# A change to a kernel

A Trainium2 kernel in raw Bass. Each change is traced through the code before it is run; then its result is given, and at the end why.

## The inputs

From the reference program:

~~~python
kernel_name = 'mk_seq_preln_d2_jaxref_r8_c55f4f'
~~~

The reference program's inputs, by name, type and shape:

~~~text
L0_attn_x: float32 [4, 1024, 128]
L0_attn_Wq: float32 [128, 128]
L0_attn_bq: float32 [128]
L0_attn_Wk: float32 [128, 128]
L0_attn_bk: float32 [128]
L0_attn_Wv: float32 [128, 128]
L0_attn_bv: float32 [128]
L0_attn_Wo: float32 [128, 128]
L0_attn_bo: float32 [128]
L0_ffn_W1: float32 [8, 128, 512]
L0_ffn_b1: float32 [8, 512]
L0_ffn_W2: float32 [8, 512, 128]
L0_ffn_b2: float32 [8, 128]
L0_ffn_Wr: float32 [128, 8]
L0_ffn_br: float32 [8]
L0_ffn_gamma: float32 [128]
L0_ffn_beta: float32 [128]
L1_attn_W_qkv: float32 [384, 128]
L1_attn_b_qkv: float32 [384]
L1_attn_W_out: float32 [128, 128]
L1_attn_b_out: float32 [128]
L1_ffn_gate_w: float32 [8, 128]
L1_ffn_w_gate: float32 [8, 128, 176]
L1_ffn_w_up: float32 [8, 128, 176]
L1_ffn_w_down: float32 [8, 176, 128]
L1_ffn_sw_gate: float32 [128, 352]
L1_ffn_sw_up: float32 [128, 352]
L1_ffn_sw_down: float32 [352, 128]
~~~

## The kernel

This version passes the check below. Parts that the changes do not touch are left out, as marked.

~~~python
from contextlib import ExitStack
import numpy as np
import concourse.bass as bass
from concourse import mybir
ALU = mybir.AluOpType
ACT = mybir.ActivationFunctionType
AX = mybir.AxisListType.X
F32 = mybir.dt.float32
BF16 = mybir.dt.bfloat16
I32 = mybir.dt.int32
U32 = mybir.dt.uint32
P = 128
B, SEQ, D = 4, 1024, 128
# ... lines 14 to 16 left out
IB = SEQ // P
CT = 4
CW = CT * P
# ... lines 20 to 105 left out
def setup(nc, k, inp, ln0):
    freed = []
    with ExitStack() as ctx:
# ... lines 109 to 138 left out
        def _(sp):
            for b in range(B):
                sp.dma_start(k.x[:, b * IB:(b + 1) * IB, :], xv[:, b * IB:(b + 1) * IB, :]).then_inc(x_in[b], 16)
# ... lines 142 to 180 left out
        def _(dve):
# ... lines 182 to 188 left out
            for b in range(B):
                dve.wait_ge(x_in[b], 16)
                for t in range(b * IB, (b + 1) * IB):
# ... lines 192 to 439 left out
                        mm = pe.matmul(v_ps[c % VB][:, t, :], rows(t), k.wv[layer][:, :], start=True, stop=True)
                    mm.then_inc(v_done, 1)
                if lead:
                    pe.wait_ge(cov_v, COV_V * b + 2)
                    pe.wait_ge(qcq_s, b * CB + 1)
                    pe.matmul(work_ps[:, D:D + 1], k.wk[1][:, :], mean_x[:, :], start=True, stop=True)
                    pe.matmul(work_ps[:, 0:D], gram_x[:, :], k.wk[1][:, :], start=True, stop=True).then_inc(cov_p, 1)
                    pe.wait_ge(cov_v, COV_V * b + 5)
                    pe.matmul(gramw_ps[:, :], k.wk[1][:, :], gram_w[:, :], start=True, stop=True).then_inc(cov_p, 1)
                    pe.wait_ge(cov_v, COV_V * b + 6)
                    pe.transpose(work_ps[0:H, 0:D], mean_bd[:, 0, :], k.ident[:, :]).then_inc(cov_p, 1)
                    pe.wait_ge(cov_v, COV_V * b + 8)
                    pe.matmul(work_ps[:, 0:D], mean_bdT[:, :], mean_bdT[:, :], start=True, stop=True).then_inc(cov_p, 1)
                    pe.wait_ge(cov_v, COV_V * b + 9)
                    for c in range(CB):
                        n = b * CB + c
                        pe.wait_ge(qcq_s, n + 1)
                        pe.wait_ge(q_s, CB + n + 1)
                        pe.matmul(work_ps[:, :], cov[:, :], qf[c][:, :], start=True, stop=True).then_inc(y_s, 1)
                        pe.wait_ge(est_v, 2 * n + 1)
                        pe.wait_ge(qcq_s, n + 2)
                        for t in range(CT):
                            pe.matmul(est_ps[:, t, 0:H], qcq[:, t * P:(t + 1) * P], k.head_of[:, :], start=True, stop=True)
                            mm = pe.matmul(est_ps[:, t, H:2 * H], qf[c][:, t * P:(t + 1) * P], mean_bd[:, 1, :], start=True, stop=True)
                        mm.then_inc(est_s, 1)
        @block.sync
        def _(sp):
            for c in range(CB):
                sp.nop().then_inc(stored[c], 1)
            def store(b):
                for c in range(CB):
                    n = b * CB + c
                    cols = slice(c * CW, (c + 1) * CW)
                    done = SPLITS * CB + SPLITS * n + SPLITS
                    sp.wait_ge(v_s, VB + n + 1)
                    sp.dma_start(k.v_rows[layer][bass.ds(n * CW, CW), :].rearrange("(t p) d -> p t d", p=P), vst[c][:, :, :]).then_inc(stored[c], 16)
                    sp.wait_ge(qsplit, done)
                    for s in range(SPLIT):
                        sp.dma_start(k.q_parts[s, bass.ds(b * D, D), cols], qp[c][:, s, :]).then_inc(stored[c], 16)
                    sp.wait_ge(ksplit, done)
                    for s in range(SPLIT):
                        sp.dma_start(k.k_parts[s, bass.ds(b * D, D), cols], kp[c][:, s, :]).then_inc(stored[c], 16)
            if layer == 0:
                def fill(x):
                    for rows, odd in ((slice(64, P), 0), (slice(0, 64), 1)):
                        cols = slice((2 * x + odd) * 2 * SEQ, (2 * x + odd + 1) * 2 * SEQ)
                        for dst, const in ((k.qs, k.fill[0]), (k.ks, k.fill[1])):
                            sp.dma_start(dst[rows, cols], const[rows, :]).then_inc(blank_s[x], 16)
                fill(0)
                store(0)
                fill(1)
                store(1)
                fill(2)
                store(2)
                fill(3)
                store(3)
                sp.wait_ge(blank_s[1], 64)
                load_pass0(sp, k, 1)
                sp.wait_ge(blank_s[2], 64)
                sp.wait_ge(blank_s[3], 64)
            else:
                with sp.Fori(0, B) as b:
                    store(b)
            for c in range(CB):
                sp.wait_ge(stored[c], free(B))
def load_pass0(queue, k, x):
    at_x = slice(x * G0 * HD, (x + 1) * G0 * HD)
    first = (x % 4) * (G0 * SEQ)
    pair_of = lambda part, e: part.rearrange("(e d a) t -> e d (a t)", e=2, a=2)[e:e + 1]
    pairs_of = lambda part, e: part.rearrange("y (e d a) t -> y e d (a t)", e=2, a=2)[:, e]
    arrived = k.kq_in[x % 2]
    for e in range(2):
        cols = slice(first + e * 2 * SEQ, first + (e + 1) * 2 * SEQ)
        for u, n in ((0, 3), (1, 3), (2, 2)):
            at = 64 * e + u * SPLIT * HD
            queue.dma_start(k.qs[at:at + n * HD, cols], pair_of(k.q_parts[u, at_x, :], e).broadcast_to([n, HD, 2 * SEQ])).then_inc(arrived, 16)
            queue.dma_start(k.ks[at:at + n * HD, cols], pairs_of(k.k_parts[0:n, at_x, :], e)).then_inc(arrived, 16)
        at = 64 * (1 - e)
        queue.dma_start(k.qs[at:at + HD, cols], pair_of(k.q_parts[2, at_x, :], e)).then_inc(arrived, 16)
        queue.dma_start(k.ks[at:at + HD, cols], pair_of(k.k_parts[2, at_x, :], e)).then_inc(arrived, 16)
# ... lines 520 to 531 stand in the diff
            return ctx.enter_context(nc.semaphore(f"a0_{name}"))
        def sb(name, shape, dt=F32):
            return ctx.enter_context(nc.sbuf_tensor(f"a0_{name}", shape, dt))
        qs, ks = k.qs, k.ks
        vst = sb("vst", [P, 2, IB, G * HD])
        vx = sb("vx", [P, IB, G * 32])
        mx, top = sb("mx", [P, 2, G * IB]), sb("top", [P, G * IB])
        parts, left = sb("parts", [G * IB, SPLIT, P], BF16), sb("left", [G * IB, P])
        den16, rec16 = sb("den16", [P, 2, 16]), sb("rec16", [P, 2, 16])
        eT = sb("eT", [P, 4, G, CW])
        num, rden = sb("num", [P, 2, CW]), sb("rden", [P, 2, CW])
        S = [ctx.enter_context(nc.psum_tensor(f"a0_S{i}", [P, CW], F32)) for i in range(4)]
        ST = [ctx.enter_context(nc.psum_tensor(f"a0_ST{i}", [P, CW], F32)) for i in range(2)]
        O = [ctx.enter_context(nc.psum_tensor(f"a0_O{i}", [P, CW], F32)) for i in range(2)]
        ones_s, v_in, max_in, packed_s = (sem(x) for x in ("ones", "v_in", "max_in", "packed"))
        kq_in = k.kq_in
        score_s, max_s, turn_s, part_s = sem("score"), sem("max"), sem("turn"), sem("part")
        sturn_s, e_done, pv, oc, ctx_s, vx_s = (sem(x) for x in ("sturn", "exp", "pv", "o_copied", "ctx", "vx"))
        den_in, rec_s, rden_in = sem("den_in"), sem("rec"), sem("rden_in")
        block = ctx.enter_context(nc.Block())
        def run(slot, lead=None):
            for p in range(-AHEAD, 0):
                slot(None, p)
            for p in range(NB_):
                slot(0, p)
            with lead.Fori(1, ITERS - 2) as it:
                for p in range(NB_):
                    slot(it, p)
            for it in (ITERS - 2, ITERS - 1):
                for p in range(NB_):
# ... lines 562 to 572 stand in the diff
        def topped(it, p, at):
            if it is None:
                return 0 if p == at - NA else None
            if p != at or (isinstance(it, int) and it + 1 >= ITERS):
                return None
# ... lines 578 to 584 stand in the diff
        DMAS_Q, DMAS_MAX, DMAS_REC = LOADS0, 2 * SPLIT, G + 1
        col = lambda j: (j % 2 * 2 + j // 2) * SEQ
        PARTS = 5
        @block.sync
        def _(sp):
            def load_v(x):
                sp.dma_start(vst[:, bass.ds(x % 2, 1), :, :].rearrange("p o i c -> p (o i) c"),
                             k.v_rows[0][bass.ds((x // 4) * SEQ, SEQ), bass.ds((x % 4) * (G * HD), G * HD)].rearrange("(i p) c -> p i c", p=P)).then_inc(v_in, 16)
            def store_max(x):
                sp.wait_ge(part_s, PARTS * x + PARTS)
                for s in range(SPLIT):
                    for e in range(2):
                        at = (HD if e else STACK) + s
                        sp.dma_start(qs[at:at + 1, half(x) + e * 2 * SEQ:half(x) + (e + 1) * 2 * SEQ].rearrange("o (c q) -> o c q", q=P),
                                     parts[16 * e:16 * e + 16, s, :]).then_inc(max_in, 16)
            def step(it):
                if it + 3 < ITERS:
                    sp.wait_ge(score_s, NA * it + (AHEAD + 2))
                    load_pass0(sp, k, it + 3)
                if it + 1 < ITERS:
                    sp.wait_ge(vx_s, 2 * it + 1)
                    load_v(it + 1)
                    store_max(it + 1)
            load_v(0)
            sp.wait_ge(kq_in[0], 16 * DMAS_Q)
            load_pass0(sp, k, 2)
            store_max(0)
            for it in range(ITERS):
                step(it)
            sp.wait_ge(max_in, 16 * DMAS_MAX * ITERS)
            sp.wait_ge(v_in, 16 * ITERS)
        @block.tensor
        def _(pe):
            def turn(x):
                pe.wait_ge(part_s, PARTS * x + 1)
                pe.transpose(S[0][0:G * IB, 3 * P:4 * P], top[:, :], k.ident[:, :]).then_inc(turn_s, 1)
            def slot(it, p):
                x, r, na = max_piece(it, p)
                if x is None and topped(it, p, TURNAT) is not None:
                    turn(topped(it, p, TURNAT))
                if x is not None and p % 2 == 0:
                    i, j0, lo, hi = A[r]
                    if r == 0:
                        pe.wait_ge(kq_in[x % 2], 16 * DMAS_Q * (x // 2 + 1))
# ... lines 629 to 634 stand in the diff
                        rows = slice(64 * (j % 2), 64 * (j % 2) + 64)
                        mm = pe.matmul(S[j][:, 0:hi - lo], qs[rows, half(x) + col(j) + i * P:half(x) + col(j) + (i + 1) * P],
                                       ks[rows, half(x) + col(j) + lo:half(x) + col(j) + hi], start=True, stop=not diag)
                        if not diag:
                            mm.then_inc(score_s, 1)
                    if diag:
                        for j in (j0, j0 + 1):
                            pe.matmul(S[j][:, hi - lo - P:hi - lo], k.ident_b[:, :], k.causal_b[:, :],
                                      start=False, stop=True).then_inc(score_s, 1)
                if live(it):
                    hf, kb, lo, hi = GROUPS[p // G]
                    j = p % G
                    if p == 0:
                        pe.wait_ge(max_in, 16 * DMAS_MAX * (it + 1))
                    if not (isinstance(it, int) and it == 0 and p < 2):
                        pe.wait_ge(e_done, it * NB_ + (p - 1))
                    diag = lo == kb * P
                    mm = pe.matmul(ST[p % 2][:, 0:hi - lo], ks[:, half(it) + col(j) + kb * P:half(it) + col(j) + (kb + 1) * P],
                                   qs[:, half(it) + col(j) + lo:half(it) + col(j) + hi], start=True, stop=not diag)
                    if diag:
                        mm = pe.matmul(ST[p % 2][:, 0:P], k.causal_b[:, :], k.ident_b[:, :], start=False, stop=True)
                    mm.then_inc(sturn_s, 1)
                xv = it if p >= PV_LAG else before(it)
                if live(xv) and (p - PV_LAG) % G == 0:
                    gi = ((p - PV_LAG) % NB_) // G
                    hf, kb, lo, hi = GROUPS[gi]
                    pe.wait_ge(e_done, xv * NB_ + (G * gi + G))
                    if gi == 0:
                        pe.wait_ge(vx_s, 2 * xv + 1)
                    if hf == 1 and kb == IB // 2:
                        pe.wait_ge(vx_s, 2 * xv + 2)
                    if gi in (0, FIRST_HALF) and not (isinstance(xv, int) and xv == 0):
                        pe.wait_ge(oc, 2 * xv - (1 if gi == 0 else 0))
                    for j in range(G):
                        mm = pe.matmul(O[hf][32 * j:32 * j + 32, lo - hf * CW:hi - hf * CW], vx[:, kb, 32 * j:32 * j + 32],
                                       eT[:, gi % 4, j, 0:hi - lo], start=(kb == 0), stop=(kb == (hf + 1) * IB // 2 - 1))
                    mm.then_inc(pv, 1)
            for it, ps in [(None, range(-AHEAD, 0))] + [(it, range(NB_)) for it in range(ITERS)] + [(ITERS, range(NB_ // 2))]:
                for p in ps:
                    slot(it, p)
        @block.scalar
        def _(act):
            def slot(it, p):
                if live(it):
                    hf, kb, lo, hi = GROUPS[p // G]
                    gi = p // G
                    act.wait_ge(sturn_s, it * NB_ + (p + 1))
                    if p % G == 0 and not (isinstance(it, int) and it == 0 and gi < 4):
                        act.wait_ge(pv, it * NG + (gi - 3))
                    act.activation(eT[:, gi % 4, p % G, 0:hi - lo], ST[p % 2][:, 0:hi - lo], ACT.Exp, scale=SCALE0).then_inc(e_done, 1)
            for p in range(NB_):
                slot(0, p)
            with act.Fori(1, ITERS) as it:
                for p in range(NB_):
                    slot(it, p)
        @block.gpsimd
        def _(pool):
            vxv = vx[:, :, :].rearrange("p i (j c) -> p i j c", c=32)
            def copy_v(x, part):
                src = vst[:, bass.ds(x % 2, 1), part * IB // 2:(part + 1) * IB // 2, :].rearrange("p o i c -> p (o i) c")
                pool.tensor_copy(vxv[:, part * IB // 2:(part + 1) * IB // 2, :, 0:HD],
                                 src.rearrange("p i (j d) -> p i j d", d=HD)).then_inc(vx_s, 1)
            def normalize(x, hf):
                if hf == 0 and not (isinstance(x, int) and x < 4):
                    pool.wait_ge(packed_s, 16 * G * (x - 3))
                pool.wait_ge(rden_in, 16 * DMAS_REC * (2 * x + hf + 1))
                pool.tensor_tensor(ctxT[:, bass.ds(x % 4, 1), hf * CW:(hf + 1) * CW].rearrange("p o t -> p (o t)"),
                                   num[:, hf, :], rden[:, hf, :], ALU.mult).then_inc(ctx_s, 1)
            def gather(x, hf):
                pool.wait_ge(oc, 2 * x + hf + 1)
                pool.dma_start(den16[:, hf, :], num[HD::32, hf, :].rearrange("j (b c) -> j b c", c=16)).then_inc(den_in, 16)
            def spread(x, hf):
                pool.wait_ge(rec_s, 2 * x + hf + 1)
                pool.wait_ge(ctx_s, 2 * x + hf + 1)
                pool.dma_start(k.den_rows[hf].rearrange("j (b c) -> (j b) c", c=16), rec16[:, hf, :]).then_inc(rden_in, 16)
                pool.wait_ge(rden_in, 16 * (DMAS_REC * (2 * x + hf) + 1))
                for j in range(G):
                    pool.dma_start(rden[32 * j:32 * j + HD, hf, :], k.den_rows[hf, j:j + 1, :].broadcast_to([HD, CW])).then_inc(rden_in, 16)
            def pack(x):
                pool.wait_ge(ctx_s, 2 * x + 3)
                if x > 0:
                    pool.wait_ge(packed_s, 16 * G * x)
                for j in range(G):
                    h = (x % 4) * G + j
                    pool.dma_start(packed[h * HD:(h + 1) * HD, (x // 4) * SEQ:(x // 4 + 1) * SEQ],
                                 ctxT[32 * j:32 * j + HD, x % 4, :]).then_inc(packed_s, 16)
            def step(it):
                if it > 0:
                    pool.wait_ge(pv, NG * it)
                    copy_v(it, 1)
                    gather(it - 1, 1)
                    spread(it - 1, 1)
                gather(it, 0)
                if it > 0:
                    normalize(it - 1, 1)
                    pack(it - 1)
                if it + 1 < ITERS:
                    pool.wait_ge(v_in, 16 * it + 32)
                    pool.wait_ge(pv, NG * it + 8)
                    copy_v(it + 1, 0)
                spread(it, 0)
                normalize(it, 0)
            pool.memset(vx[:, :, :], 0.0).then_inc(ones_s, 1)
            pool.memset(rden[:, :, :], 1.0).then_inc(ctx_s, 1)
            pool.wait_ge(ones_s, 1)
            pool.memset(vxv[:, :, :, HD:HD + 1], 1.0).then_inc(ones_s, 1)
            pool.wait_ge(ones_s, 2)
            pool.wait_ge(v_in, 16)
            copy_v(0, 0)
            copy_v(0, 1)
            for it in range(ITERS):
                step(it)
            gather(ITERS - 1, 1)
            spread(ITERS - 1, 1)
            normalize(ITERS - 1, 1)
            pack(ITERS - 1)
            pool.wait_ge(packed_s, 16 * G * ITERS)
        @block.vector
        def _(dve):
            dve.memset(mx[:, 1, :], GONE)
            dve.drain()
            def slot(it, p):
                x = topped(it, p, TOPAT)
                if x is not None:
                    dve.wait_ge(max_s, NA * x + NA)
                    if not (isinstance(x, int) and x == 0):
                        dve.wait_ge(turn_s, x)
                    dve.tensor_tensor(top[:, :], mx[:, 0, :], mx[:, 1, :], ALU.max).then_inc(part_s, 1)
                turned = S[0][0:G * IB, 3 * P:4 * P]
                x = topped(it, p, TURNAT + 1)
                if x is not None:
                    dve.wait_ge(part_s, PARTS * x + 2)
                    dve.scalar_tensor_tensor(left[:, :], turned, -1.0, parts[:, 0, :], ALU.mult, ALU.subtract).then_inc(part_s, 1)
                x, r, na = max_piece(it, p)
                if x is not None:
                    i, j, lo, hi = A[r]
                    dve.wait_ge(score_s, na + 1)
                    if r == 0 and not (it is None and x == 0):
                        dve.wait_ge(part_s, PARTS * x - (PARTS - 1))
                    dve.tensor_reduce(mx[:, lo // CW, col(j) // P + i:col(j) // P + i + 1], S[j][:, 0:hi - lo], AX, ALU.max).then_inc(max_s, 1)
                x = topped(it, p, TURNAT)
                if x is not None:
                    dve.wait_ge(turn_s, x + 1)
                    if not (isinstance(x, int) and x == 0):
                        dve.wait_ge(max_in, 16 * DMAS_MAX * x)
                    dve.tensor_scalar(parts[:, 0, :], turned, -1.0, None, ALU.mult).then_inc(part_s, 1)
                x = topped(it, p, TURNAT + 2)
                if x is not None:
                    dve.wait_ge(part_s, PARTS * x + 3)
                    dve.tensor_copy(parts[:, 1, :], left[:, :]).then_inc(part_s, 1)
                x = topped(it, p, TURNAT + 3)
                if x is not None:
                    dve.wait_ge(part_s, PARTS * x + 4)
                    dve.tensor_tensor(parts[:, 2, :], left[:, :], parts[:, 1, :], ALU.subtract).then_inc(part_s, 1)
                for at, hf, y in ((COPY1, 1, before(it)), (COPY0, 0, it)):
                    if p == at and live(y):
                        dve.wait_ge(pv, NG * y + (FIRST_HALF if hf == 0 else NG))
                        if not (isinstance(y, int) and y == 0):
                            dve.wait_ge(ctx_s, 2 * y + hf)
                        dve.tensor_copy(num[:, hf, :], O[hf][:, :]).then_inc(oc, 1)
                for at, hf, y in ((RDEN1, 1, before(it)), (RDEN0, 0, it)):
                    if p == at and live(y):
                        dve.wait_ge(den_in, 16 * (2 * y + hf + 1))
                        if not (isinstance(y, int) and y == 0):
                            dve.wait_ge(rden_in, 16 * DMAS_REC * (2 * y + hf - 1))
                        dve.reciprocal(rec16[:, hf, :], den16[:, hf, :]).then_inc(rec_s, 1)
            run(slot, dve)
def out_project(nc, k, layer, ctx_all):
    with ExitStack() as ctx:
        def sem(name):
            return ctx.enter_context(nc.semaphore(f"o{layer}_{name}"))
        def sb(name, shape, dt=F32):
            return [ctx.enter_context(nc.sbuf_tensor(f"o{layer}_{name}{c}", shape, dt)) for c in range(CB)]
        def ps(name, shape):
            return [ctx.enter_context(nc.psum_tensor(f"o{layer}_{name}{c}", shape, F32)) for c in range(CB)]
        c_in, cT = sb("c_in", [P, CT, D]), sb("cT", [D, CW])
        cT_ps, y_ps = ps("cT_ps", [D, CW]), ps("y_ps", [P, CT, D])
        c_s, turned, cT_s, y_s, x_s, bias_s = (sem(x) for x in ("c", "turned", "cT", "y", "x", "bias"))
        block = ctx.enter_context(nc.Block())
        @block.gpsimd
        def _(pool):
            with pool.Fori(0, B) as b:
                for c in range(CB):
                    n = b * CB + c
                    pool.wait_ge(turned, n + 1)
                    quads = ctx_all[:, :, :].rearrange("p t d -> p (t d)").rearrange("p (b g i e) -> p b i g e", b=B, g=H // 4, i=IB)
                    pool.tensor_copy(c_in[c][:, :, :].rearrange("p t (g e) -> p t g e", g=H // 4),
                                     quads[:, bass.ds(b, 1), c * CT:(c + 1) * CT].rearrange("p o i g e -> p (o i) g e")).then_inc(c_s, 1)
                    x = k.x[:, bass.ds(n * CT, CT), :]
                    pool.tensor_tensor(x, x, k.bo_all[layer][:, :].rearrange("p (o d) -> p o d", o=1).broadcast_to([P, CT, D]), ALU.add).then_inc(bias_s, 1)
        @block.tensor
        def _(pe):
            for c in range(CB):
                pe.nop().then_inc(turned, 1)
                pe.nop().then_inc(y_s, 1)
            with pe.Fori(0, B) as b:
                for c in range(CB):
                    n = b * CB + c
                    pe.wait_ge(c_s, n + 1)
                    pe.wait_ge(cT_s, n + 1)
                    for t in range(CT):
                        mm = pe.transpose(cT_ps[c][:, t * P:(t + 1) * P], c_in[c][:, t, :], k.ident[:, :])
                    mm.then_inc(turned, 1)
                for c in range(CB):
                    n = b * CB + c
                    pe.wait_ge(cT_s, CB + n + 1)
                    pe.wait_ge(x_s, n + 1)
                    for t in range(CT):
                        mm = pe.matmul(y_ps[c][:, t, :], cT[c][:, t * P:(t + 1) * P], k.wo[layer][:, :], start=True, stop=True)
                    mm.then_inc(y_s, 1)
        @block.scalar
        def _(act):
            for c in range(CB):
                act.nop().then_inc(cT_s, 1)
            with act.Fori(0, B) as b:
                for c in range(CB):
                    n = b * CB + c
                    act.wait_ge(turned, CB + n + 1)
                    act.wait_ge(y_s, n + 1)
                    act.activation(cT[c][:, :], cT_ps[c][:, :], ACT.Copy).then_inc(cT_s, 1)
        @block.vector
        def _(dve):
            for c in range(CB):
                dve.nop().then_inc(x_s, 1)
            with dve.Fori(0, B) as b:
                for c in range(CB):
                    n = b * CB + c
                    dve.wait_ge(bias_s, n + 1)
                    dve.wait_ge(y_s, CB + n + 1)
                    at = bass.ds(n * CT, CT)
                    dve.tensor_tensor(k.x[:, at, :], y_ps[c][:, :, :], k.x[:, at, :], ALU.add).then_inc(x_s, 1)
def attention1(nc, k, search, ctx_all):
    UN, QU, GU = 64, 16, 8
    ITERS, TOTAL = NT * H // UN, NT * H
    QUADS, GROUPS = TOTAL // 4, TOTAL // 8
    PAIRS, PAIR = B * H // 4, 4 * IB
# ... lines 871 to 876 left out
    with ExitStack() as ctx:
# ... lines 878 to 883 left out
        v = sb("v", [P, 2, IB, 4 * (HD + 1)])
# ... lines 885 to 916 left out
        S = [ctx.enter_context(nc.psum_tensor(f"a1_S{i}", [P, SEQ], F32)) for i in range(2)]
# ... lines 918 to 937 left out
        PV_PARTS = ((0, 3), (3, 6), (6, IB))
# ... lines 939 to 947 left out
        def _(sp):
# ... lines 949 to 960 left out
            def store_max(q):
# ... lines 962 to 964 left out
                m, i = q // IB, q % IB
                rows = qs[STACK:ROWS, m % 2 * 4 * SEQ:(m % 2 + 1) * 4 * SEQ].rearrange("s (h i g r) -> s h i g r", h=4, i=IB, g=4)
# ... lines 967 to 971 left out
            sp.dma_start(ks[STACK:ROWS, :].rearrange("s (h t) -> s h t", t=P),
                         ones_b[:, :].rearrange("s (o t) -> s o t", o=1).broadcast_to([SPLIT, 8 * IB, P])).then_inc(ones_in, 16)
# ... lines 974 to 977 left out
            for m in range(PAIRS):
                for i in range(IB):
                    store_max(m * IB + i)
# ... lines 981 to 984 left out
                    if i == 4 and 0 < m < PAIRS - 1:
                        sp.wait_ge(pv, IB * m + 1)
# ... lines 987 to 990 left out
        def _(pe):
# ... lines 992 to 994 left out
            def slot(it, h):
                n = lagged(it, h, 0, UN, TOTAL)
                if n is not None:
# ... lines 998 to 1001 left out
                    for lo in range(0, SEQ, CW):
                        mm = pe.matmul(S[h % 2][:, lo:lo + CW], qs[0:STACK, tile(h):tile(h) + P], ks[0:STACK, base(h) + lo:base(h) + lo + CW],
                                       start=True, stop=True)
                    mm.then_inc(s_done, 1)
                for piece, (kb0, kb1) in enumerate(PV_PARTS):
# ... lines 1007 to 1016 left out
                    for kb in range(kb0, kb1):
                        for j in range(4):
                            mm = pe.matmul(O[32 * j:32 * j + HD + 1, :], v[:, h0 // PAIR, kb, j * (HD + 1):(j + 1) * (HD + 1)],
                                           eT[:, h0 % RING + j, kb * P:(kb + 1) * P], start=(kb == 0), stop=(kb == IB - 1))
                    if kb1 == IB:
# ... lines 1022 to 1031 left out
                if lagged(it, h, OTL, UN, TOTAL) is not None and ends(h, OTL):
# ... lines 1033 to 1036 left out
                    pe.wait_ge(checked, min(latest, GROUPS) if isinstance(it, int) else latest)
                    pe.transpose(OT[:, 0:P], oT[((h - OTL) // 4) % 2][:, :], k.ident[:, :]).then_inc(ot, 1)
                if lagged(it, h, TURN, UN, TOTAL) is not None:
# ... lines 1040 to 1047 left out
                    for kb in range(IB):
                        block_of = slice(kb * P, (kb + 1) * P)
                        pe.matmul(ST[:, block_of], ks[:, base(hl) + kb * P:base(hl) + (kb + 1) * P], qs[:, tile(hl):tile(hl) + P], start=True, stop=False)
# ... lines 1051 to 1359 left out
def experts0(nc, k, inp, packed, ln1):
    UPS, MS = FC0 * CB, 2 * B
    with ExitStack() as ctx:
# ... lines 1363 to 1400 left out
        with nc.Block() as block:
# ... lines 1402 to 1476 left out
            def _(act):
                def deviation(b):
                    act.wait_ge(var_s, b + 1)
                    act.activation(std[:, b * IB:(b + 1) * IB], var[:, b * IB:(b + 1) * IB], ACT.Sqrt).then_inc(std_s, 1)
# ... lines 1481 to 1494 left out
            def _(dve):
# ... lines 1496 to 1505 left out
                def add_stats(n):
# ... lines 1507 to 1515 left out
                    if n % CB == CB - 1:
                        of_batch = slice(n // CB * IB, (n // CB + 1) * IB)
                        dve.drain()
                        dve.tensor_scalar(var[:, of_batch], mv[:, of_batch, 1], LN_EPS, None, ALU.add).then_inc(var_s, 1)
                def norm_add(n):
                    tiles = slice(n * CT, (n + 1) * CT)
                    if n % CB == 0:
                        of_batch = slice(n // CB * IB, (n // CB + 1) * IB)
# ... lines 1524 to 1707 left out
def experts1(nc, k, inp, out):
# ... lines 1709 to 1716 left out
    with ExitStack() as ctx:
# ... lines 1718 to 1738 left out
        G_ps, U_ps, W_ps, Y_ps = ps("G", [P, CW]), ps("U", [P, CW]), ps("W", [P, CW]), ps("Y", [P, CW])
# ... lines 1740 to 2000 left out
~~~

## The check

Each version is built for the chip and then run in the instruction-level simulator with its race detector on. The run must end, and the outputs must be finite and agree with the reference within bounds. A version can fail by a data race, a semaphore race, a deadlock, NaN or inf, wrong values, a read of memory that it has not written, or a refusal by the build. The simulator fills memory that was never written with NaN and refuses most reads of bytes that still belong to an earlier tile.

## Change 1, to the kernel above

~~~diff
--- before.py
+++ after.py
@@ -520,12 +520,19 @@
 def attention0(nc, k, ctxT, packed):
     G = 4
     ITERS = B * (H // G)
-    A = [(i, j, lo, min(lo + CW, (i + 1) * P)) for i in range(IB) for lo in range(0, (i + 1) * P, CW) for j in range(G)]
+    LEAD = 4
     GROUPS = [(hf, kb, max(hf * CW, kb * P), (hf + 1) * CW) for hf in range(2) for kb in range((hf + 1) * IB // 2)]
+    strips = [(i, lo, min(lo + CW, (i + 1) * P)) for i in range(IB) for lo in range(0, (i + 1) * P, CW)]
+    A = []
+    for g in range(len(GROUPS)):
+        hf, kb, lo, hi = GROUPS[(g - LEAD) % len(GROUPS)]
+        strip = next(s for s in strips if s[2] - s[1] == hi - lo)
+        strips.remove(strip)
+        A += [(strip[0], j, strip[1], strip[2]) for j in range(G)]
     NA, NG = len(A), len(GROUPS)
     NB_ = G * NG
     FIRST_HALF = (IB // 2)
-    AHEAD = NA + NA // 2
+    AHEAD = NA + G * LEAD
     assert NA == NB_
     with ExitStack() as ctx:
         def sem(name):
@@ -562,11 +569,12 @@
                     slot(it, p)
             for p in range(NB_ // 2):
                 slot(ITERS, p)
+        SPLIT_AT = NA - G * LEAD
         def max_piece(it, p):
             if it is None:
                 n = AHEAD + p
                 return n // NA, n % NA, n
-            x, r = (it + 1, p + NA // 2) if p < NA // 2 else (it + 2, p - NA // 2)
+            x, r = (it + 1, p + G * LEAD) if p < SPLIT_AT else (it + 2, p - SPLIT_AT)
             return (None, None, None) if isinstance(it, int) and x >= ITERS else (x, r, it * NB_ + (AHEAD + p))
         def live(it):
             return it is not None and not (isinstance(it, int) and it >= ITERS)
@@ -578,7 +586,7 @@
             return it + 1
         before = lambda it: None if it is None or (isinstance(it, int) and it == 0) else it - 1
         half = lambda x: (x % 4) * (G * SEQ)
-        TOPAT, TURNAT = NA // 2, NA // 2 + 4
+        TOPAT, TURNAT = SPLIT_AT, SPLIT_AT + 2
         PV_LAG = G + 2
         COPY0, RDEN0 = G * FIRST_HALF + 4, G * FIRST_HALF + 14
         COPY1, RDEN1 = 4, 14
@@ -629,6 +637,7 @@
                     if not (it is None and na < 4):
                         pe.wait_ge(max_s, na - 2)
                     if topped(it, p, TURNAT) is not None:
+                        pe.wait_ge(max_s, na - 1)
                         turn(topped(it, p, TURNAT))
                     diag = hi == (i + 1) * P
                     for j in (j0, j0 + 1):
~~~

### Trace

1. The diff, hunk by hunk.
- Hunk 1: `A` is rebuilt from `strips`, matched by width to `GROUPS[(g - LEAD) % 12]`; `LEAD = 4`. Touches the order of score matmuls into `S[0..3]` and of writes to `mx`.
- Hunk 1, end: `AHEAD` goes from 72 to 64. Touches the prologue and `sp.wait_ge(score_s, NA * it + (AHEAD + 2))`.
- Hunk 2: `SPLIT_AT = 32`; `max_piece` offsets change from 24/24 to 16/32.
- Hunk 3: `TOPAT, TURNAT` go from 24, 28 to 32, 34. Touches `top`, `turned` (`S[0]` columns 384:512), `parts`, `left`, `part_s`, `turn_s`, `max_in`.
- Hunk 4: a new `pe.wait_ge(max_s, na - 1)` before the in-loop `turn`.

2. Building `A`. With IB = 8, CW = 512, the `GROUPS` widths are 512, 384, 256, 128, 512×5, 384, 256, 128. The strips are six of 512 and two each of 384, 256, 128, so `next` always finds one. In order g = 0..11 uses groups 8..11, 0..7:
(3,0,512), (2,0,384), (1,0,256), (0,0,128), (4,0,512), (6,512,896), (5,512,768), (4,512,640), (5,0,512), (6,0,512), (7,0,512), (7,512,1024).
NA = 48 = NB_, so the assert holds. Pairs (j0, j0+1) still start at even r. Every `mx[:, lo // CW, col + i]` entry is written once per x, and the entries never written in `mx[:, 1, :]` keep `GONE`.

3. Piece numbering. `na = it*48 + 64 + p`. For it = 0, p = 0: (x, r) = (1, 16), and 48 + 16 = 64 agrees. For p = 32: (2, 0), na = 96. The prologue covers n = 0..63, up to (1, 15). The sequence has no gap or repeat.

4. Slots of `topped`. In the loop it fires at p = `at` for x = it + 1; in the prologue at p = at − 48: TOPAT at −16 (n = 48), TURNAT at −14 (n = 50). So `top` is formed at r = 0 of the next x, after `dve.wait_ge(max_s, NA * x + NA)`, and the reduce of r = 0 waits `part_s ≥ 5x − 4`, which is that `top`. `mx` is ordered.

5. What the turn slot now holds. TURNAT is r = 2 of the next x: `A[2] = (3, 2, 0, 512)`, writing `S[2]`, `S[3]`. The transpose writes `S[0][0:32, 384:512]`. `A[0] = (3, 0, 0, 512)` occupies all 512 columns of `S[0]`, including those. Can the transpose overwrite scores before piece r = 0 is reduced? At the first turn na = 50; the new wait is `max_s ≥ 49`, met when piece 48 (r = 0, `S[0]`) is reduced. The added line closes that overwrite. The old wait, `max_s ≥ 48`, still covers pieces 46, 47 for `S[2]`, `S[3]`.

6. Deadlock at the turn? `turn` waits `part_s ≥ 1`, raised at DVE slot n = 48, which needs only `max_s ≥ 48`. PE then issues the transpose and the matmuls for pieces 50, 51. DVE slot n = 50 waits `score_s ≥ 51`, reduces, then waits `turn_s ≥ 1`. Every wait has an earlier producer.

7. Readers of `turned`. Two DVE instructions read it:
- slot TURNAT (n = 50): reduce of piece 50 on `S[2]` (max_s becomes 51), then `tensor_scalar(parts[:, 0, :], turned, ...)` (part_s becomes 2).
- slot TURNAT + 1 (n = 51): `scalar_tensor_tensor(left, turned, ...)` (part_s becomes 3), then reduce of piece 51 (max_s becomes 52).

8. The next PE write to `S[0]`. It is slot n = 52, r = 4: `A[4] = (2, 0, 0, 384)`, `pe.matmul(S[0][:, 0:384], ...)` on 128 partitions. Its only new wait is `pe.wait_ge(max_s, na - 2)`, that is `max_s ≥ 50`. That value arrives when piece 49 is reduced, in DVE slot n = 49, before both reads of step 7 are issued. Does any other PE wait order them? In the prologue `live(None)` is false and `before(None)` is None, so PE slots 50 to 52 hold no `e_done`, `max_in` or `oc` wait. PE never waits on `part_s ≥ 2` or `≥ 3`. So the matmul of piece 52 is unordered with both reads of `turned`.

9. Do the bytes overlap? Piece 52 writes columns 0:384, and its diagonal matmul (hi = 384 = 3·128) writes 256:384. `turned` is 384:512. The addresses are disjoint. `S[0]` is [128, 512] fp32, one 2 KiB bank, and partitions 0:32 are quadrant 0, which the matmul also writes. The Trainium skill, page "PSUM — Partial Sum Buffer", states that a TensorE write and a VectorE read of one bank and quadrant collide even at different columns, and that PSUM must be guarded by bank and quadrant rather than by address. This pair is such a conflict.

10. How the old numbering compares. Old TURNAT was r = 4, `A[4] = (1, 0, 0, 256)`: the transpose and the matmul into `S[0][:, 0:256]` stood in the same PE slot, behind `max_s ≥ 50` with na = 52. DVE read `turned` after `wait_ge(score_s, 53)`, which is the completion of that slot's `S[0]` matmuls. The next `S[0]` write, na = 56, waited `max_s ≥ 54`; the reduce raising 54 (piece 53) stands after both reads on the DVE queue, which the same PSUM page calls strict FIFO. Both sides of the reads were fenced by semaphores. The move to r = 2 puts an `S[0]` write two slots after the turn instead of four, and the fence needed would be `max_s ≥ 52` where the code has 50.

11. Timing of the overlap. PE: transpose, two 512-wide matmuls and two diagonal ones (pieces 50, 51), then piece 52 at once, since `max_s ≥ 50` is likely already met. DVE: reduce of piece 50 after `score_s ≥ 51`, then the first read of `turned`. The matmul of piece 52 may land during that reduce rather than during the read; real overlap is possible, while the missing ordering is present on every schedule and recurs at p = 36 of every trip (it = 0: na = 100, wait `max_s ≥ 98`, reads fenced only by 100; the `e_done` waits come from ACT).

12. Byte overlap later. n = 56, r = 8 waits `max_s ≥ 54`, after both reads. The first full-width rewrite is r = 16. The data in `turned` is therefore not overwritten early; `start=True` clears bits only, and the diagonal accumulate follows its own `start=True` with no transpose into that bank between.

13. Remaining places. SP: `score_s ≥ 48·it + 66` still exceeds 48(it + 1), and `load_pass0(it + 3)` targets quarter (it + 3) % 4, last used in trip it − 1; piece 48·it + 65 is PE slot (it, 1), after all of trip it − 1. `kq_in`: the load of x = it + 3 is issued after PE passed the wait for x = it + 1 at (it − 1, 32). `store_max(it + 1)` needs part_s from slot 37, before PE's `max_in` wait at p = 0 of the next trip. `load_pass0(it + 4)` needs PE slot (it + 1, 1), and is needed at (it + 2, 32). Last trips: x ≥ ITERS gives None, and `turn` runs through the `x is None` branch at p = 34, after `part_s` implies all reduces finished. The tail `range(NB_ // 2)` covers p < 24 only, with nothing topped. No cycle appears.

14. Weighing. Counts, coverage of `mx` and the liveness of waits all close, and values should be right. The one fault is the unordered pair in bank `S[0]`, quadrant 0: the matmul `S[0][:, 0:384]` at r = 4 against the two DVE reads of `turned`, first met in the prologue at n = 52. The columns are disjoint, so detection depends on the conflict being judged by bank; the check names a PSUM bank conflict as a race. The forecast is a data race.

Verdict before the run: it fails with a data race (chance of passing: 25 in 100).

### Result

The version failed with a data race.

~~~text
PsumBankConflict: PSUM bank conflict (core 0): DVE READ(a0_S0) and the earlier PE WRITE(a0_S0) both use PSUM bank 0, partitions 0-31, and nothing orders them: the earlier instruction is PE instruction #179 and engine DVE is only synchronized with PE instructions through #175.
Prior Instruction I-1295 :  PE Matmult out=[dt.float32@a0_S0_set+256:[[512, 128], [1, 128]]] in=[dt.bfloat16@causal_b_set:[[128, 128], [1, 128]], dt.bfloat16@ident_b_set:[[128, 128], [1, 128]]] start_tensor_calc=False stop_tensor_calc=True tile_size=(128, 128) tile_position=(0, 0)  update:S[a0_score]++1
Current Instruction I-7014 : DVE TensorScalarPtr wait:S[a0_turn]>=1 out=[dt.bfloat16@a0_parts_set:[[384, 32], [1, 128]]] in=[dt.float32@a0_S0_set+384:[[512, 32], [1, 128]], -1] op0=AluOpType.mult reverse0=False op1=AluOpType.bypass reverse1=False apply_transpose=False is_tensor_scalar_addr=False is_scalar_tensor_tensor=False is_tensor_tensor_scan=False negate_second_output=False  update:S[a0_part]++1
~~~

## Trying a fix

Steps 8 and 9 found it: PE #179 is piece 52's diagonal matmul, writing `a0_S0+256`; DVE reads `a0_S0+384`, ordered only through PE #175. Before r = 4, PE needs `part_s` at 5x + 3, which covers both `turned` reads.

~~~diff
--- before.py
+++ after.py
@@ -640,4 +640,6 @@
                         pe.wait_ge(max_s, na - 1)
                         turn(topped(it, p, TURNAT))
+                    if topped(it, p, TURNAT + 2) is not None:
+                        pe.wait_ge(part_s, PARTS * topped(it, p, TURNAT + 2) + 3)
                     diag = hi == (i + 1) * P
                     for j in (j0, j0 + 1):
~~~

The subtract that raises `part_s` to 5x + 3 itself waits for 5x + 2, so the new wait puts both reads before the r = 4 write, in the prologue and every trip. The risk is a cycle: those reads need only pieces 50 and 51, the transpose and an earlier `max_in` count, all issued before the wait. A second hidden fault remains possible, but none shows in the printed code. Chance of passing: 88 in 100.

The patched version passed the check.

The run confirms the new wait; the patched version was not run on a chip. It cures the fault and keeps the change, giving up only PE's freedom to run ahead at r = 4 until `left` is formed. "every trip" is false: the wait sits under `x is not None`, false at p = 36 in the last two trips. Nor do the reads need piece 51: the subtract precedes its reduce.

## Why change 1 failed

The Trainium skill, page "PSUM — Partial Sum Buffer", says such a pair collides on trn2 when it overlaps in time, with an error status and wrong reads; this version was not run on a chip. So bank and quadrant decide, not columns. Before the change, the turn shared its slot with the `S[0]` matmuls, and the next write to that bank waited for a reduce queued behind both reads.

The trace in hindsight. The forecast was right. Steps 8 and 9 decided it, and the run settles step 14's doubt: the conflict is judged by bank.

Three details are false, and none bears on the verdict. Step 13 puts piece 48·it + 65 in PE slot (it, 1), and `load_pass0(it + 4)` behind slot (it + 1, 1); PE issues pieces in pairs at even p, so the slots are (it, 0) and (it + 1, 0), still after all of the previous trip. Step 11 says the pair recurs at p = 36 of every trip; in the last two trips no `S[0]` matmul is issued there, since `max_piece` gives None. Step 14 says that the check names a PSUM bank conflict as a race; the check as printed names a data race and no bank conflict, and only the result ties the two.

To carry over. When a change moves a TensorE result that shares a PSUM bank and quadrant with other TensorE outputs, find the next TensorE write to that bank and quadrant that the VectorE or ScalarE reads of the result do not themselves wait for, and check that its wait, or an earlier one on its queue, orders it after every one of those reads, even where the columns are disjoint.
